# A change to a kernel

A Trainium2 kernel in raw Bass. Each change is traced through the code before it is run; then its result is given, and at the end why.

## The inputs

The reference program's inputs, by name, type and shape:

~~~text
L0_attn_x: float32 [1, 8192, 512]
L0_attn_wq: float32 [512, 512]
L0_attn_bq: float32 [512]
L0_attn_wk: float32 [512, 512]
L0_attn_bk: float32 [512]
L0_attn_wv: float32 [512, 512]
L0_attn_bv: float32 [512]
L0_attn_wbeta: float32 [512, 16]
L0_attn_bbeta: float32 [16]
L0_attn_wo: float32 [512, 512]
L0_attn_bo: float32 [512]
L0_attn_w1: float32 [512, 2048]
L0_attn_b1: float32 [2048]
L0_attn_w2: float32 [2048, 512]
L0_attn_b2: float32 [512]
L0_attn_ln1_scale: float32 [512]
L0_attn_ln2_scale: float32 [512]
L0_ffn_Win: float32 [512, 64]
L0_ffn_bin_: float32 [64]
L0_ffn_W1: float32 [64, 16]
L0_ffn_b1: float32 [64, 16]
L0_ffn_W2: float32 [64, 16]
L0_ffn_b2: float32 [64]
L0_ffn_Wout: float32 [64, 512]
L0_ffn_bout: float32 [512]
~~~

## The kernel

This version passes the check below. Parts that the changes do not touch are left out, as marked.

~~~python
from contextlib import ExitStack
import concourse.bass as bass
import concourse.mybir as mybir
import numpy as np
F32 = mybir.dt.float32
F32R = mybir.dt.float32r
ALU = mybir.AluOpType
ACT = mybir.ActivationFunctionType
AX = mybir.AxisListType
P = 128
D = 512
NF = D // P
HEADS, HD = 16, 32
GROUPS = HEADS // 4
DFF = 2048
NM = DFF // P
TOK = 512
NB = TOK // P
SUP = 1024
CH = 32
NC = SUP // CH
# ... lines 22 to 24 left out
K2, V2, Q2, P2, B2 = range(5)
WIDE = 2 * CH
LN_EPS, RMS_EPS, NORM_EPS = 1e-5, 1e-6, 1e-6
SHORT = {"allow_slow_non_contiguous": True}
C_ID, C_GM, C_BD, C_EYE, C_POW, C_END = 0, 128, 192, 196, 228, 244
# ... lines 30 to 44 left out
KINDS = ("v", "q", "k")
# ... lines 46 to 48 left out
def solver_slots(systems):
    slots = [[] for _ in range(2 * NC * systems)]
    turn = 1200
    for s in range(1, systems):
        steps = [("turn", n, turn) for n in range(GROUPS)]
        for j in range(1, CH - 1):
            w = 3 * (CH - 1 - j) * j + 64
            steps += [("mul", j, w), ("add", j, w)]
        steps += [("back", n, turn) for n in range(GROUPS)]
        begin, end = max(0, 2 * (NC * (s - 1) - 8)), 2 * (NC * s - 8)
        share = sum(w for _, _, w in steps) / (end - begin - 1)
        credit, at = 0, 0
        for half in range(begin, end):
            credit += share
            while at < len(steps) and (credit > 0 or half == end - 1):
                credit -= steps[at][2]
                slots[half].append((s, *steps[at][:2]))
                at += 1
    return slots
def macaron(nc, a, consts, out, x1_d, z_d, heads_d, lt_d):
    T = a["L0_attn_x"].shape[1]
    NT, NS = T // TOK, T // SUP
    CHUNKS = NS * NC
    NBLK = T // P
# ... lines 73 to 87 left out
    def heads(b):
        return b.rearrange("p h j -> p (h j)")
    with ExitStack() as top:
        def sems(names):
            return [top.enter_context(nc.semaphore(n)) for n in names.split()]
        def sbuf(stack, name, shape, dt=F32):
            return stack.enter_context(nc.sbuf_tensor(name, shape, dt))
        bank = [top.enter_context(nc.psum_tensor(f"bank{i}", [P, 512], F32)) for i in range(8)]
        cst = sbuf(top, "cst", [P, C_END])
        win = sbuf(top, "win", [P, NF, P])
        wout = sbuf(top, "wout", [P, D])
        w1t = sbuf(top, "w1t", [P, 8])
        b1t = sbuf(top, "b1t", [P, 8])
        w2t = sbuf(top, "w2t", [P, 8])
# ... lines 102 to 107 stand in the diff
        eye = cst[:, C_EYE:C_POW]
        neg_half, pos_half = cst[:, C_POW:C_POW + 4], cst[:, C_POW + 8:C_POW + 9]
        d_par, o_zb2, a_half, v_fold, done1, done2 = sems("d_par o_zb2 a_half v_fold done1 done2")
        PAR = 16 * 15
        d_x, d_x1, (p_win, p_wout) = sems("d_x0 d_x1"), sems("d_s0 d_s1"), sems("p_win p_wout")
        d_stage = sems(" ".join(f"d_stage{i}" for i in range(8)))
        STAGED2 = 32
        STAGED3 = [48] * 4 + [16] * 4
        with ExitStack() as st:
# ... lines 117 to 133 left out
            bias = {n: sbuf(st, f"b{n}", [P, GROUPS]) for n in KINDS}
# ... lines 135 to 137 left out
            X = [sbuf(st, f"X{i}", [P, NB, D]) for i in range(2)]
            Y = [sbuf(st, f"Y{i}", [P, NB, D]) for i in range(2)]
            xT1 = sbuf(st, "xT", [P, NF, TOK])
            hT1 = sbuf(st, "hT_hi", [P, NF, TOK], F32R), sbuf(st, "hT_lo", [P, NF, TOK], F32R)
            relu1 = [sbuf(st, f"relu{i}", [P, TOK]) for i in range(2)]
# ... lines 143 to 150 stand in the diff
                   for n in KINDS for k in range(NF)]
        d_w1, d_k, d_v, d_q, d_b, d_p, d_lts = sems("d_w d_k d_v d_q d_b d_p d_lts")
        SMALL1 = 16 * 9
        p_xt, p_ht, p_proj, p_gram = sems("p_xt p_ht p_proj p_gram")
        a_y0, a_y1, a_xT, a_hi, a_relu, a_ev, a_sq, a_whi, a_wb = sems(
            "a_y0 a_y1 a_xT a_hi a_relu a_ev a_sq a_whi a_wb")
        v_bn0, v_ag0, v_nm0, v_xb, v_g, v_x1, v_bn1, v_ag1, v_nm1, v_ri, v_h, v_lo = sems(
            "v_bn0 v_ag0 v_nm0 v_xb v_g v_x1 v_bn1 v_ag1 v_nm1 v_ri v_h v_lo")
        v_bs, v_V, v_K, v_nrm, v_rn, v_kn, v_KT, v_kbT, v_lt, v_P, v_wbc, v_wb, v_wlo = sems(
            "v_bs v_V v_K v_nrm v_rn v_kn v_KT v_kbT v_lt v_P v_wbc v_wb v_wlo")
        o_z, o_rs0, o_rs1, o_ri, o_bg, o_pow, o_kb = sems("o_z o_rs0 o_rs1 o_ri o_bg o_pow o_kb")
# ... lines 162 to 165 left out
        def sp_project(e):
            def load_x(t):
                i = t % 2
                if t >= 2:
                    e.wait_ge(d_x1[i], 16 * (t // 2))
                    e.wait_ge(a_y1, 4 * (t - 1))
                e.dma_start(X[i][:, :, :], x_v[t]).then_inc(d_x[i], 16)
            def store_x1(t):
                e.wait_ge(v_x1, 4 * t + 4)
                e.dma_start(x1_v[t], X[t % 2][:, :, :]).then_inc(d_x1[t % 2], 16)
            def slot(t, k):
                return heads_d[t * TC:(t + 1) * TC, :, k, :].rearrange("c p x -> p c x")
# ... lines 178 to 182 left out
            def store_q(t):
                e.wait_ge(a_ev, 13 * t + PROJ_AT["q", 3] + 1)
                e.dma_start(slot(t, Q2), chunked(qk[:, 0, :, :, :])).then_inc(d_q, 16)
# ... lines 186 to 188 left out
            def store_b(t):
                e.wait_ge(o_kb, 4 * t + 4)
                e.dma_start(slot(t, B2), chunked(kbuf[:, :, :, :])).then_inc(d_b, 16)
            def store_gram(t):
# ... lines 193 to 195 left out
                e.dma_start(slot(t, P2), chunked(pb[:, :, :, :])).then_inc(d_p, 16)
# ... lines 197 to 232 left out
        def pe_project(e):
# ... lines 234 to 237 left out
            def turn_x(t, f):
                bk = X_BANK[f]
                e.wait_ge(a_y0, 4 * t + 4)
# ... lines 241 to 268 left out
            def project(t, j):
# ... lines 270 to 276 left out
                for f in range(NF):
# ... lines 278 to 280 left out
                    m = product(e, bank[bk][:, :], (w[0][:, f, c], w[1][:, f, c]),
# ... lines 282 to 284 left out
            def gram(t, n):
# ... lines 286 to 290 left out
                for i in range(4):
                    for h in range(4):
                        r, c = slice(32 * h, 32 * h + 32), 4 * (n % 4) + i
                        m = e.matmul(bank[bk][r, i * WIDE:(i + 1) * WIDE].rearrange("p (s i) -> p s i", s=2),
# ... lines 295 to 307 left out
            for t in range(NT):
# ... lines 309 to 326 left out
                for what, n in TURNS:
                    if what == "g":
                        gram(t, n)
                    elif what == "h" and t + 1 < NT:
                        turn_h(t + 1, n)
                    elif what == "x" and t + 2 < NT:
                        turn_x(t + 2, n)
            for n in range(4, 16):
                gram(NT - 1, n)
        def act_project(e):
            def norm0(t, b):
                i = t % 2
# ... lines 339 to 353 stand in the diff
                    e.wait_ge(p_win, t)
                e.activation(xT1[:, f, :], bank[X_BANK[f]][:, :], ACT.Copy).then_inc(a_xT, 1)
            def h_turned(t, f):
                e.wait_ge(p_ht, 4 * t + f + 1)
# ... lines 358 to 362 left out
                e.activation(hT1[0][:, f, :], bank[H_BANK[f]][:, :], ACT.Copy,
                             scale=ln1[:, f:f + 1]).then_inc(a_hi, 1)
            def relus(t, *hs):
                for h in hs:
# ... lines 367 to 372 left out
                    e.activation(relu1[h % 2][:, :], bank[WIN_BANK][:, :], ACT.Relu, bias=b1t[:, h:h + 1],
                                 scale=w1t[:, h:h + 1]).then_inc(a_relu, 1)
            def evict(t, j):
# ... lines 376 to 379 left out
                if kind == "b":
                    if t:
                        proj_free(t, j)
                    e.activation(proj[slot][:, :], bank[bk][:, :], ACT.Sigmoid,
                                 bias=bbeta[:, 0:1]).then_inc(a_ev, 1)
                elif kind == "v":
                    proj_free(t, j)
                    e.activation(proj[slot][:, :], bank[bk][:, :], ACT.Identity,
                                 bias=bias[kind][:, g4:g4 + 1]).then_inc(a_ev, 1)
                elif kind == "q":
# ... lines 390 to 392 left out
                    e.activation(qk[:, 0, :, g4, :], blocks(bank[bk][:, :]), ACT.Identity,
                                 bias=bias[kind][:, g4:g4 + 1]).then_inc(a_ev, 1)
                else:
                    if t:
                        e.wait_ge(p_gram, 16 * (t - 1) + 4 * g4 + 4)
                    elif g4 == 0:
                        e.wait_ge(v_wb, 1)
                    e.activation(rawk[:, :, g4, :], blocks(bank[bk][:, :]), ACT.Identity,
                                 bias=bias[kind][:, g4:g4 + 1]).then_inc(a_ev, 1)
            def proj_free(t, j):
# ... lines 403 to 408 left out
                elif m >= 0:
# ... lines 410 to 416 left out
            def split(i):
                e.wait_ge(d_stage[i % 8], 16 * (i // 8 + 1))
                e.activation(pieces1[i][1], stage1[i % 8], ACT.Copy).then_inc(a_whi, 1)
# ... lines 420 to 431 left out
            e.activation(wout[:, :], wout[:, :], ACT.Copy, scale=0.5).then_inc(a_half, 1)
            e.activation(boutb[:, :], boutb[:, :], ACT.Copy, scale=0.5).then_inc(a_half, 1)
# ... lines 434 to 439 left out
            e.activation(wp["b"][0][:, :, :], wbeta, ACT.Copy).then_inc(a_wb, 1)
# ... lines 441 to 462 left out
            for t in range(NT):
# ... lines 464 to 503 left out
                for what, n in TURNS:
                    if what == "h" and t + 1 < NT:
                        h_turned(t + 1, n)
                    elif what == "x" and t + 2 < NT:
                        x_turned(t + 2, n)
            square(NT - 1, 3)
        def dve_project(e):
            def stats0(t, b):
                e.wait_ge(d_x[t % 2], 16 * (t // 2 + 1))
                e.bn_stats(stats1[0][:, b, :], X[t % 2][:, b, :]).then_inc(v_bn0, 1)
            def mean0(t):
                e.wait_ge(v_bn0, 4 * t + 4)
                if t:
                    e.wait_ge(a_y0, 4 * t)
                for b in range(NB):
                    m = e.bn_aggr(mv1[0][:, b, :], stats1[0][:, b, :])
# ... lines 520 to 526 stand in the diff
                e.wait_ge(a_y0, 4 * t + b + 1)
                if t == 0 and b == 0:
                    e.wait_ge(a_half, 2)
                e.tensor_tensor(X[i][:, b, :], X[i][:, b, :], boutb[:, :], ALU.add).then_inc(v_xb, 1)
            def sums(t, *hs):
                g = g1[t % 2]
                for h in hs:
                    e.wait_ge(a_relu, 8 * t + h + 1)
                    if h == 0:
                        if t >= 2:
                            e.wait_ge(p_wout, 4 * (t - 1))
                        e.tensor_scalar(g[:, :], relu1[0][:, :], w2t[:, 0:1], b2t[:, 0:1],
                                        ALU.mult, ALU.add).then_inc(v_g, 1)
                    else:
                        e.wait_ge(v_g, 8 * t + h)
                        e.scalar_tensor_tensor(g[:, :], relu1[h % 2][:, :], w2t[:, h:h + 1], g[:, :],
                                               ALU.mult, ALU.add).then_inc(v_g, 1)
            def add_ffn(t):
                for b in range(NB):
                    e.wait_ge(p_wout, 4 * t + b + 1)
                    e.wait_ge(v_xb, 4 * t + b + 1)
                    e.tensor_tensor(X[t % 2][:, b, :], bank[6 + b % 2][:, :], X[t % 2][:, b, :],
                                    ALU.add).then_inc(v_x1, 1)
            def stats_x1(t, b):
                e.wait_ge(v_x1, 4 * t + 4)
                e.bn_stats(stats1[1][:, b, :], X[t % 2][:, b, :]).then_inc(v_bn1, 1)
            def mean1(t):
                e.wait_ge(v_bn1, 4 * t + 4)
                if t:
                    e.wait_ge(v_h, 4 * t)
                for b in range(NB):
# ... lines 558 to 567 stand in the diff
                e.tensor_scalar(ri[:, :], ri[:, :], RMS_EPS, None, ALU.add).then_inc(v_ri, 1)
            def scale_h(t, b):
                e.wait_ge(a_y1, 4 * t + b + 1)
                if b == 0:
                    e.wait_ge(o_ri, t + 1)
                e.tensor_scalar(Y[t % 2][:, b, :], Y[t % 2][:, b, :], ri[:, b:b + 1], None,
                                ALU.mult).then_inc(v_h, 1)
            def h_low(t, f):
                e.wait_ge(a_hi, 4 * t + f + 1)
                e.scalar_tensor_tensor(hT1[1][:, f, :], bank[H_BANK[f]][:, :], ln1[:, f:f + 1], hT1[0][:, f, :],
                                       ALU.mult, ALU.subtract).then_inc(v_lo, 1)
# ... lines 579 to 595 left out
            def norms(t, g4):
                e.wait_ge(a_sq, 4 * t + g4 + 1)
                e.tensor_reduce(nrm[:, g4 * TC:(g4 + 1) * TC], sq[:, :, :], AX.X, ALU.add).then_inc(v_nrm, 1)
            def scale_k(t, g4):
                u, n = slice(g4 * TC, (g4 + 1) * TC), 4 * t + g4
                K = kb2[t % 2][:, :, g4, :]
                e.wait_ge(o_pow, n + 1)
                e.tensor_scalar(nrm[:, u], nrm[:, u], NORM_EPS, None, ALU.add).then_inc(v_rn, 1)
# ... lines 604 to 606 left out
                e.tensor_tensor(K, K, rn[:, u].unsqueeze(2).broadcast_to([P, TC, HD]), ALU.mult).then_inc(v_kn, 1)
# ... lines 608 to 614 left out
            def mask(t, n):
                g4, c = n // 4, slice(4 * (n % 4), 4 * (n % 4) + 4)
                gb = bank[6 + n % 2][:, 0:4 * WIDE].rearrange("p (u s i) -> p u s i", s=2, i=CH)
# ... lines 618 to 621 left out
                e.tensor_tensor(ltb[:, c, g4, :], gb[:, :, 1, :], gmask[:, 0:1, :].broadcast_to([P, 4, CH]),
                                ALU.mult).then_inc(v_lt, 1)
                e.tensor_tensor(pb[:, c, g4, :], gb[:, :, 0, :], gmask[:, 1:2, :].broadcast_to([P, 4, CH]),
                                ALU.mult).then_inc(v_P, 1)
            def split(i):
                e.wait_ge(a_whi, i + 1)
                e.tensor_tensor(pieces1[i][2], stage1[i % 8], pieces1[i][1], ALU.subtract).then_inc(v_wlo, 1)
            e.wait_ge(d_par, PAR)
            e.scalar_tensor_tensor(b1t[:, :], w1t[:, :], bint[:, 0:1], b1t[:, :],
                                   ALU.mult, ALU.add).then_inc(v_fold, 1)
# ... lines 632 to 679 left out
            for t in range(NT):
# ... lines 681 to 764 left out
                for what, n in TURNS:
                    if what == "g":
                        mask(t, n)
                    elif what == "h" and t + 1 < NT:
# ... lines 769 to 775 left out
            turn_kb(NT - 1, 3)
            for n in range(12, 16):
                mask(NT - 1, n)
# ... lines 779 to 796 stand in the diff
            def betas(t):
                e.wait_ge(v_bs, t + 1)
                if t >= 2:
                    e.wait_ge(o_kb, 4 * (t - 1))
                e.tensor_copy(bg1[t % 2][:, :, :], bs[:, :, 0:GROUPS]).then_inc(o_bg, 1)
            def root(t, g4):
                e.wait_ge(v_nrm, 4 * t + g4 + 1)
                u = slice(g4 * TC, (g4 + 1) * TC)
                e.tensor_tensor(nrm[:, u], nrm[:, u], pos_half.broadcast_to([P, TC]), ALU.pow).then_inc(o_pow, 1)
            def beta_k(t, g4):
# ... lines 807 to 813 left out
                e.tensor_tensor(kbuf[:, :, g4, :], kb2[t % 2][:, :, g4, :],
                                bg1[t % 2][:, :, g4:g4 + 1].broadcast_to([P, TC, HD]), ALU.mult).then_inc(o_kb, 1)
# ... lines 816 to 843 left out
        with ExitStack() as st:
            wo = sbuf(st, "wo_hi", [P, NF, D], F32R), sbuf(st, "wo_lo", [P, NF, D], F32R)
            bo = sbuf(st, "bo", [P, D])
            ringA = sbuf(st, "ringA", [P, 4, 3, P])
            ringB = sbuf(st, "ringB", [P, 4, 3, P])
            lt = sbuf(st, "lt", [P, NC, GROUPS, CH])
            xt = [sbuf(st, f"xt{i}", [P, NC, GROUPS, CH]) for i in range(2)]
            sysf = sbuf(st, "sysf", [P, GROUPS, CH * (CH + 1)])
            tmp = sbuf(st, "tmp", [P, GROUPS, 16 * 15])
            nR = [sbuf(st, f"nR{i}", [P, GROUPS, CH]) for i in range(2)]
            de = [sbuf(st, f"de{i}", [P, GROUPS, HD]) for i in range(2)]
            sT = [sbuf(st, f"sT{i}", [P, GROUPS, HD]) for i in range(2)]
# ... lines 856 to 865 stand in the diff
        sysb = sysf[:, :, 0:CH * CH].rearrange("p n (i j) -> p n i j", i=CH)
# ... lines 867 to 882 stand in the diff
            return bank[B_OUT[q % 2]][:, 0:2 * P].rearrange("p (n t) -> p n t", n=GROUPS)
        def sp_delta(e):
            def load_system(s):
                if s:
                    e.wait_ge(v_turn, 4 * s)
                e.dma_start(lt[:, :, :, :], lt_d[s]).then_inc(d_lt, 16)
            def load_a(c):
                if c >= 4:
                    e.wait_ge(p_R, c - 3)
                if c % NC == 0:
                    e.wait_ge(v_back, 4 * (c // NC) + 4)
                e.dma_start(ringA[:, c % 4, RK:RV + 1, :], heads_d[c, :, K2:V2 + 1, :]).then_inc(d_A[c % 4], 16)
                e.dma_start(ringA[:, c % 4, RX, :],
                            xt[(c // NC) % 2][:, c % NC, :, :].rearrange("p n i -> p (n i)")).then_inc(d_A[c % 4], 16)
# ... lines 897 to 909 stand in the diff
                e.wait_ge(v_z, 8 * blk + 16)
                e.dma_start(z_d[blk * P:(blk + 1) * P, :], zb[blk % 2][:, :]).then_inc(d_z[blk % 2], 16)
            load_system(0)
# ... lines 913 to 915 left out
            load_system(1)
            for c in range(4):
                load_b(c)
# ... lines 919 to 936 stand in the diff
                    for h in range(4):
                        r = slice(32 * h, 32 * h + 32)
                        m = e.matmul(out[r, n, :], lhsT[r, n, :], rhs[r, n, :], start=first and n == 0, stop=True,
                                     skip_group_check=True)
                return m
            def split(b):
                return b.rearrange("p (n d) -> p n d", n=GROUPS)
            def place(j):
                return split(bank[B_DELTA[j // 2]][:, j % 2 * P:(j % 2 + 1) * P])
            def outputs(j):
# ... lines 947 to 953 stand in the diff
            def out_state(j):
                tiles(outputs(j), sT[j % 2], split(ringB[:, j, RQ, :]), j % 2 == 0)
            def state(j, first=False):
                tiles(split(bank[B_STATE][:, 0:P]), split(ringB[:, j, RB, :]), de[j % 2], first).then_inc(p_state, 1)
            def out_delta(j):
                tiles(outputs(j), de[j % 2], split(ringB[:, j, RP, :]), False).then_inc(p_o, 1)
            def out_product(ks):
                for k in ks:
                    f, (x, y) = k // 3, ((0, 0), (0, 1), (1, 0))[k % 3]
                    m = e.matmul(bank[B_WO][:, :], oh[x][:, f, :], wo[y][:, f, :], start=k == 0, stop=k == 11)
                    if k == 11:
                        m.then_inc(p_wo, 1)
            e.wait_ge(done1, 5)
            for j in range(2):
                e.wait_ge(d_A[j], 32)
                ahead(j)
            for j in range(4):
                if j:
                    e.wait_ge(a_state, 2 * j)
                else:
# ... lines 974 to 1053 stand in the diff
                e.wait_ge(p_delta, c + 1)
                e.activation(heads(de[c % 2][:, :, :]), bank[B_DELTA[(c // 2) % 2]][:, c % 2 * P:(c % 2 + 1) * P],
                             ACT.Copy).then_inc(a_delta, 2)
            def state(c):
                e.wait_ge(p_state, c + 1)
                e.activation(heads(sT[(c + 1) % 2][:, :, :]), bank[B_STATE][:, 0:P], ACT.Copy).then_inc(a_state, 2)
            def high(q):
                e.wait_ge(p_o, 2 * q + 2)
                if q >= 2:
                    e.wait_ge(p_wo, q // 2)
# ... lines 1064 to 1074 stand in the diff
                e.activation(wo[0][:, k, :], stage2[k], ACT.Copy).then_inc(a_wohi, 1)
            keys(0)
            for c in range(CHUNKS):
                blk, at = divmod(c, 4)
# ... lines 1079 to 1092 stand in the diff
                    e.wait_ge(d_lt, 16 * (s + 1))
                if s:
                    e.wait_ge(v_back, 4 * (s - 1) + n + 1)
                e.transpose(sysb[:, n, :, :], lt[:, :, n, :].rearrange("p c i -> p i c")).then_inc(v_turn, 1)
            def back(s, n):
                e.wait_ge(v_sol, SOLVES * (s + 1))
                if n == 0:
                    e.wait_ge(o_sol, (SOLVES + 1) * (s + 1))
                    if s >= 2:
                        for j in range(4):
                            e.wait_ge(d_A[j], 32 * (NC // 4) * (s - 1))
                e.transpose(xt[s % 2][:, :, n, :].rearrange("p c i -> p i c"), sysb[:, n, :, :]).then_inc(v_back, 1)
            def solve(s, kind, j):
                rows, n = CH - 1 - j, SOLVES * s + 2 * (j - 1)
                N = sysb[:, 0:3, :, :]
                tt = tmp[:, 0:3, 0:rows * j].rearrange("p n (i k) -> p n i k", i=rows)
                if kind == "mul":
                    if j == 1:
                        e.wait_ge(v_turn, 4 * s + 4)
                    else:
                        e.wait_ge(v_sol, n)
                    e.tensor_tensor(tt, N[:, :, j + 1:CH, j:j + 1].broadcast_to([P, 3, rows, j]),
                                    N[:, :, j:j + 1, 0:j].broadcast_to([P, 3, rows, j]), ALU.mult).then_inc(v_sol, 1)
                else:
                    e.wait_ge(v_sol, n + 1)
                    e.tensor_tensor(N[:, :, j + 1:CH, 0:j], N[:, :, j + 1:CH, 0:j], tt, ALU.add).then_inc(v_sol, 1)
            def solver(c, half):
                for s, kind, j in SLOTS[2 * c + half]:
                    if kind == "turn":
                        turn(s, j)
                    elif kind == "back":
                        back(s, j)
                    else:
                        solve(s, kind, j)
# ... lines 1127 to 1152 stand in the diff
                solve(0, "mul", j)
                solve(0, "add", j)
            for n in range(GROUPS):
                back(0, n)
            for k in range(NF):
                e.wait_ge(a_wohi, k + 1)
# ... lines 1159 to 1175 stand in the diff
        def pool_delta(e):
            def solve(s, kind, j):
                rows, n = CH - 1 - j, (SOLVES + 1) * s + 2 * j - 1
                N = sysb[:, 3, :, :]
                tt = tmp[:, 3, 0:rows * j].rearrange("p (i k) -> p i k", i=rows)
                if kind == "mul":
                    if j == 1:
                        e.wait_ge(v_turn, 4 * s + 4)
                        e.memset(diagonal, 1.0).then_inc(o_sol, 1)
                    else:
                        e.wait_ge(o_sol, n)
                    e.tensor_tensor(tt, N[:, j + 1:CH, j:j + 1].broadcast_to([P, rows, j]),
                                    N[:, j:j + 1, 0:j].broadcast_to([P, rows, j]), ALU.mult).then_inc(o_sol, 1)
                else:
                    e.wait_ge(o_sol, n + 1)
                    e.tensor_tensor(N[:, j + 1:CH, 0:j], N[:, j + 1:CH, 0:j], tt, ALU.add).then_inc(o_sol, 1)
            def solver(c, half):
# ... lines 1193 to 1206 stand in the diff
                if blk == 0:
                    e.wait_ge(d_bo, 16)
                e.tensor_tensor(zb[i][:, :], zb[i][:, :], bo[:, :], ALU.add).then_inc(o_yb, 1)
            e.wait_ge(done1, 5)
            e.memset(sT[0][:, :, :], 0.0).then_inc(o_s0, 1)
            for j in range(1, CH - 1):
                solve(0, "mul", j)
# ... lines 1214 to 1225 stand in the diff
            b1m = sbuf(st, "b1m", [P, NM])
            ln2 = sbuf(st, "ln2", [P, NF])
            b2b = sbuf(st, "b2b", [P, D])
            hT3 = sbuf(st, "h2_hi", [P, NF, TOK], F32R), sbuf(st, "h2_lo", [P, NF, TOK], F32R)
# ... lines 1230 to 1243 left out
        for n in range(4):
            c = slice(n * D, (n + 1) * D)
# ... lines 1246 to 1249 left out
        d_H, d_w3 = sems("d_H d_w3")
        SMALL3 = 16 * 3
        p_ht3, p_xt3, p_up, p_down = sems("p_ht3 p_xt3 p_up p_down")
        a_whi3, a_ss, a_hi3, a_xT3, a_gl, a_gh, a_y3, a_relu3 = sems(
            "a_whi3 a_ss a_hi3 a_xT3 a_gl a_gh a_y3 a_relu3")
        v_wlo3, v_ms, v_hs, v_lo3, v_gl, v_x2, v_bn3, v_ag3, v_nm3, v_g3, v_o = sems(
            "v_wlo3 v_ms v_hs v_lo3 v_gl v_x2 v_bn3 v_ag3 v_nm3 v_g3 v_o")
        o_ms, o_zx, o_sb, o_rs3, o_xb3 = sems("o_ms o_zx o_sb o_rs3 o_xb3")
        def sp_dense(e):
# ... lines 1259 to 1264 left out
            def load_x1(t):
                e.wait_ge(p_ht3, 4 * t + 4)
                if t:
                    e.wait_ge(p_xt3, 4 * t)
                e.dma_start(H[:, :, :], x1_v[t]).then_inc(d_H, 16)
# ... lines 1270 to 1280 left out
            for t in range(NT):
                load_x1(t)
# ... lines 1283 to 1379 left out
        def act_dense(e):
# ... lines 1381 to 1389 left out
            def h_turned(t, f):
# ... lines 1391 to 1396 left out
                e.activation(hT3[0][:, f, :], bank[6 + f % 2][:, :], ACT.Copy, scale=ln2[:, f:f + 1]).then_inc(a_hi3, 1)
            def gelu(t, m):
# ... lines 1399 to 1402 left out
                e.activation(gl[k][:, :], bank[k][:, :], ACT.Gelu_apprx_tanh, bias=b1m[:, m:m + 1]).then_inc(a_gl, 1)
# ... lines 1404 to 1406 left out
                e.activation(gh[k][0][:, :], gl[k][:, :], ACT.Copy).then_inc(a_gh, 1)
            def normalize(t, b):
                if b == 0:
                    e.wait_ge(v_nm3, t + 1)
                    if t + 1 < NT:
                        e.wait_ge(p_ht3, 4 * (t + 1) + 4)
                    e.wait_ge(o_zx, 4 * t + 4)
                e.activation(H[:, b, :], Z[t % 2][:, b, :], ACT.Identity, bias=nm3[:, b:b + 1],
                             scale=rs3[:, b:b + 1]).then_inc(a_y3, 1)
            def x_turned(t, f):
# ... lines 1417 to 1422 left out
                e.activation(xT3[:, f, :], bank[6 + f % 2][:, :], ACT.Copy).then_inc(a_xT3, 1)
            def relus(t, *hs):
                for h in hs:
# ... lines 1426 to 1429 left out
                    e.activation(relu3[h % 2][:, :], bank[6][:, :], ACT.Relu, bias=b1t[:, h:h + 1],
                                 scale=w1t[:, h:h + 1]).then_inc(a_relu3, 1)
            def split(i):
                e.wait_ge(d_stage[i % 8], STAGED3[i % 8] + 16 * (i // 8 + 1))
                e.activation(pieces3[i][1], stage3[i % 8], ACT.Copy).then_inc(a_whi3, 1)
# ... lines 1435 to 1471 left out
        def dve_dense(e):
# ... lines 1473 to 1504 left out
            def shift(t):
                e.wait_ge(o_rs3, 2 * t + 2)
                e.scalar_tensor_tensor(nm3[:, :], mv3[:, :, 0], -1.0, rs3[:, :], ALU.mult, ALU.mult).then_inc(v_nm3, 1)
# ... lines 1508 to 1523 left out
            def split(i):
                e.wait_ge(a_whi3, i + 1)
                e.tensor_tensor(pieces3[i][2], stage3[i % 8], pieces3[i][1], ALU.subtract).then_inc(v_wlo3, 1)
# ... lines 1527 to 1568 left out
        def pool_dense(e):
# ... lines 1570 to 1582 left out
            def deviation(t):
                e.wait_ge(v_ag3, t + 1)
                if t:
                    e.wait_ge(a_y3, 4 * t)
                e.tensor_scalar(rs3[:, :], mv3[:, :, 1], LN_EPS, None, ALU.add).then_inc(o_rs3, 1)
                e.wait_ge(o_rs3, 2 * t + 1)
                e.tensor_tensor(rs3[:, :], rs3[:, :], neg_half, ALU.pow).then_inc(o_rs3, 1)
# ... lines 1590 to 1654 left out
def kernel(**inputs):
# ... lines 1656 to 1669 left out
    T = shape[1]
# ... lines 1671 to 1673 left out
    heads_d = nc.dram_tensor("heads_scratch", (T // CH, P, 5, GROUPS * CH), f32).ap()
# ... lines 1675 to 1678 left out
~~~

## The check

Each version is built for the chip and then run in the instruction-level simulator with its race detector on. The run must end, and the outputs must be finite and agree with the reference within bounds. A version can fail by a data race, a semaphore race, a deadlock, NaN or inf, wrong values, a read of memory that it has not written, or a refusal by the build. The simulator fills memory that was never written with NaN and refuses most reads of bytes that still belong to an earlier tile. The race detector takes semaphore waits and drains, with what follows from them, as order. Queue order serves between TensorE's matmuls and transposes, except in the row-tile case below; on another engine it does not order a compute instruction's write after an earlier compute instruction's read, whatever the distance. It also counts as data races, when nothing orders them, two engines on one PSUM bank and 32-partition quadrant, reads included; two matmuls from different row tiles of one tiling mode into one bank and quadrant; and two Pool instructions in which different Q7 cores both read or both write the same 16 partitions, the cores being counted from each operand's start partition. A wait on an engine's compute instruction covers its earlier compute instructions. Most reads of SBUF or PSUM bytes last written under another tensor's name are refused, padding included.

## Change 1, to the kernel above

~~~diff
--- before.py
+++ after.py
@@ -102,6 +102,8 @@
         bint = sbuf(top, "bint", [P, 1])
         b2t = sbuf(top, "b2t", [P, 1])
         boutb = sbuf(top, "boutb", [P, D])
+        rs_x1 = sbuf(top, "rs_x1", [P, NBLK])
+        nm_x1 = sbuf(top, "nm_x1", [P, NBLK])
         ident = cst[:, C_ID:C_GM]
         gmask = cst[:, C_GM:C_BD].rearrange("p (s i) -> p s i", s=2)
         bdmask = cst[:, C_BD:C_EYE]
@@ -143,8 +145,8 @@
             g1 = [sbuf(st, f"g{i}", [P, TOK]) for i in range(2)]
             stats1 = [sbuf(st, f"stats{i}", [P, NB, 6]) for i in range(2)]
             mv1 = [sbuf(st, f"mv{i}", [P, NB, 2]) for i in range(2)]
-            rs1 = [sbuf(st, f"rs{i}", [P, NB]) for i in range(2)]
-            nm1 = [sbuf(st, f"nm{i}", [P, NB]) for i in range(2)]
+            rs1 = sbuf(st, "rs", [P, NB])
+            nm1 = sbuf(st, "nm", [P, NB])
             ri = sbuf(st, "ri", [P, NB])
             proj = [sbuf(st, f"proj{i}", [P, TOK]) for i in range(2)]
         pieces1 = [(a[f"L0_attn_w{n}"][k * P:(k + 1) * P, :], wp[n][0][:, k, :], wp[n][1][:, k, :])
@@ -339,15 +341,15 @@
                 e.wait_ge(v_nm0, t + 1)
                 if t >= 2 and b == 0:
                     e.wait_ge(p_ht, 4 * (t - 1))
-                e.activation(Y[i][:, b, :], X[i][:, b, :], ACT.Identity, bias=nm1[0][:, b:b + 1],
-                             scale=rs1[0][:, b:b + 1]).then_inc(a_y0, 1)
+                e.activation(Y[i][:, b, :], X[i][:, b, :], ACT.Identity, bias=nm1[:, b:b + 1],
+                             scale=rs1[:, b:b + 1]).then_inc(a_y0, 1)
             def norm1(t, b):
                 i = t % 2
                 e.wait_ge(v_nm1, t + 1)
                 if b == 0:
                     e.wait_ge(p_xt, 4 * t + 4)
-                e.activation(Y[i][:, b, :], X[i][:, b, :], ACT.Identity, bias=nm1[1][:, b:b + 1],
-                             scale=rs1[1][:, b:b + 1]).then_inc(a_y1, 1)
+                e.activation(Y[i][:, b, :], X[i][:, b, :], ACT.Identity, bias=nm_x1[:, NB * t + b:NB * t + b + 1],
+                             scale=rs_x1[:, NB * t + b:NB * t + b + 1]).then_inc(a_y1, 1)
             def x_turned(t, f):
                 e.wait_ge(p_xt, 4 * t + f + 1)
                 if t and f == 0:
@@ -520,7 +522,7 @@
                 m.then_inc(v_ag0, 1)
             def shift0(t):
                 e.wait_ge(o_rs0, 2 * t + 2)
-                e.scalar_tensor_tensor(nm1[0][:, :], mv1[0][:, :, 0], -1.0, rs1[0][:, :],
+                e.scalar_tensor_tensor(nm1[:, :], mv1[0][:, :, 0], -1.0, rs1[:, :],
                                        ALU.mult, ALU.mult).then_inc(v_nm0, 1)
             def add_bout(t, b):
                 i = t % 2
@@ -558,10 +560,11 @@
                     m = e.bn_aggr(mv1[1][:, b, :], stats1[1][:, b, :])
                 m.then_inc(v_ag1, 1)
             def shift1(t):
+                u = slice(NB * t, NB * t + NB)
                 e.wait_ge(o_rs1, 2 * t + 2)
-                e.scalar_tensor_tensor(nm1[1][:, :], mv1[1][:, :, 0], -1.0, rs1[1][:, :],
+                e.scalar_tensor_tensor(nm_x1[:, u], mv1[1][:, :, 0], -1.0, rs_x1[:, u],
                                        ALU.mult, ALU.mult).then_inc(v_nm1, 1)
-                e.tensor_tensor(ri[:, :], rs1[1][:, :], rs1[1][:, :], ALU.mult).then_inc(v_ri, 1)
+                e.tensor_tensor(ri[:, :], rs_x1[:, u], rs_x1[:, u], ALU.mult).then_inc(v_ri, 1)
                 e.wait_ge(v_ri, 3 * t + 1)
                 e.tensor_tensor(ri[:, :], ri[:, :], mv1[1][:, :, 1], ALU.mult).then_inc(v_ri, 1)
                 e.wait_ge(v_ri, 3 * t + 2)
@@ -779,18 +782,17 @@
         def pool_project(e):
             def deviation0(t):
                 e.wait_ge(v_ag0, t + 1)
-                e.tensor_scalar(rs1[0][:, :], mv1[0][:, :, 1], LN_EPS, None, ALU.add).then_inc(o_rs0, 1)
+                e.tensor_scalar(rs1[:, :], mv1[0][:, :, 1], LN_EPS, None, ALU.add).then_inc(o_rs0, 1)
                 e.wait_ge(o_rs0, 2 * t + 1)
                 if t == 0:
                     e.wait_ge(d_par, PAR)
-                e.tensor_tensor(rs1[0][:, :], rs1[0][:, :], neg_half, ALU.pow).then_inc(o_rs0, 1)
+                e.tensor_tensor(rs1[:, :], rs1[:, :], neg_half, ALU.pow).then_inc(o_rs0, 1)
             def deviation1(t):
+                u = slice(NB * t, NB * t + NB)
                 e.wait_ge(v_ag1, t + 1)
-                if t:
-                    e.wait_ge(a_y1, 4 * t)
-                e.tensor_scalar(rs1[1][:, :], mv1[1][:, :, 1], LN_EPS, None, ALU.add).then_inc(o_rs1, 1)
+                e.tensor_scalar(rs_x1[:, u], mv1[1][:, :, 1], LN_EPS, None, ALU.add).then_inc(o_rs1, 1)
                 e.wait_ge(o_rs1, 2 * t + 1)
-                e.tensor_tensor(rs1[1][:, :], rs1[1][:, :], neg_half, ALU.pow).then_inc(o_rs1, 1)
+                e.tensor_tensor(rs_x1[:, u], rs_x1[:, u], neg_half, ALU.pow).then_inc(o_rs1, 1)
             def inverse(t):
                 e.wait_ge(v_ri, 3 * t + 3)
                 e.tensor_tensor(ri[:, :], ri[:, :], neg_half, ALU.pow).then_inc(o_ri, 1)
@@ -856,10 +858,6 @@
             oh = sbuf(st, "oT_hi", [P, GROUPS, P], F32R), sbuf(st, "oT_lo", [P, GROUPS, P], F32R)
             x1b = [sbuf(st, f"x1b{i}", [P, D]) for i in range(2)]
             zb = [sbuf(st, f"zb{i}", [P, D]) for i in range(2)]
-            stat2 = [sbuf(st, f"stat2{i}", [P, 6]) for i in range(2)]
-            mv2 = [sbuf(st, f"mv2{i}", [P, 2]) for i in range(2)]
-            rs2 = [sbuf(st, f"rs2{i}", [P, 1]) for i in range(2)]
-            nm2 = [sbuf(st, f"nm2{i}", [P, 1]) for i in range(2)]
         stage2 = [b[:, :] for b in x1b + zb]
         RK, RV, RX = range(3)
         RQ, RP, RB = range(3)
@@ -867,16 +865,15 @@
         diagonal = sysf[:, :, :].rearrange("p n (i x) -> p n i x", x=CH + 1)[:, :, :, 0]
         SLOTS = solver_slots(NS)
         SOLVES = 2 * (CH - 2)
-        B_WO, B_R, B_DELTA, B_STATE, B_OUT = 0, (1, 3), (4, 5), 6, (7, 2)
+        B_WO, B_R, B_DELTA, B_STATE, B_OUT = 0, 1, (4, 5), 6, (7, 2)
         d_bo, d_lt = sems("d_bo d_lt")
         d_A, d_B = sems("d_A0 d_A1 d_A2 d_A3"), sems("d_B0 d_B1 d_B2 d_B3")
         d_x1b, d_z = sems("d_xb0 d_xb1"), sems("d_z0 d_z1")
         p_R, p_delta, p_state, p_o, p_wo = sems("p_R p_delta p_state p_o p_wo")
         a_wohi, a_R0, a_delta, a_state, a_y2, a_ohi = sems(
             "a_wohi a_R0 a_delta a_state a_y2 a_ohi")
-        v_wolo, v_turn, v_sol, v_back, v_olo, v_bn2, v_ag2, v_nm2, v_z = sems(
-            "v_wolo v_turn v_sol v_back v_olo v_bn2 v_ag2 v_nm2 v_z")
-        o_s0, o_sol, o_rs2, o_yb = sems("o_s0 o_sol o_rs2 o_yb")
+        v_wolo, v_turn, v_sol, v_back, v_olo, v_z = sems("v_wolo v_turn v_sol v_back v_olo v_z")
+        o_s0, o_sol, o_yb = sems("o_s0 o_sol o_yb")
         def pair_half(b, q):
             return b[:, :, q % 2 * 2 * CH:(q % 2 + 1) * 2 * CH]
         def pair_bank(q):
@@ -897,13 +894,12 @@
             def load_b(c):
                 if c >= 4:
                     e.wait_ge(p_o, c - 3)
-                e.dma_start(ringB[:, c % 4, RQ, :], heads_d[c, :, Q2, :]).then_inc(d_B[c % 4], 16)
-                e.dma_start(ringB[:, c % 4, RP:RB + 1, :], heads_d[c, :, P2:B2 + 1, :]).then_inc(d_B[c % 4], 16)
+                e.dma_start(ringB[:, c % 4, :, :], heads_d[c, :, Q2:B2 + 1, :]).then_inc(d_B[c % 4], 16)
             def load_x1(blk):
                 i = blk % 2
                 if blk >= 2:
                     e.wait_ge(a_y2, blk - 1)
-                else:
+                elif blk == 0:
                     e.wait_ge(v_wolo, 4)
                 e.dma_start(x1b[i][:, :], x1_d[blk * P:(blk + 1) * P, :]).then_inc(d_x1b[i], 16)
             def store_z(blk):
@@ -919,18 +915,31 @@
             for c in range(6):
                 load_a(c)
             load_x1(0)
-            for c in range(CHUNKS + 9):
-                blk, at = divmod(c, 4)
+            load_x1(1)
+            for blk in range(NBLK + 1):
+                c = 4 * blk
+                if c % NC == 0 and c // NC + 2 < NS:
+                    load_system(c // NC + 2)
                 if c + 6 < CHUNKS:
                     load_a(c + 6)
                 if c + 4 < CHUNKS:
                     load_b(c + 4)
-                if c % NC == 0 and c // NC + 2 < NS:
-                    load_system(c // NC + 2)
-                if at == 0 and 0 <= blk - 2 < NBLK:
+                if c + 7 < CHUNKS:
+                    load_a(c + 7)
+                if blk >= 2:
                     store_z(blk - 2)
-                if at == 3 and blk + 1 < NBLK:
+                if 1 <= blk and blk + 1 < NBLK:
                     load_x1(blk + 1)
+                if c + 5 < CHUNKS:
+                    load_b(c + 5)
+                    load_b(c + 6)
+                if c + 8 < CHUNKS:
+                    load_a(c + 8)
+                if c + 7 < CHUNKS:
+                    load_b(c + 7)
+                if c + 9 < CHUNKS:
+                    load_a(c + 9)
+            store_z(NBLK - 1)
         def pe_delta(e):
             def tiles(out, lhsT, rhs, first):
                 for n in range(GROUPS):
@@ -947,7 +956,7 @@
                 return pair_bank(j // 2)[:, :, j % 2 * CH:(j % 2 + 1) * CH]
             def ahead(j):
                 tiles(place(j), split(ringA[:, j, RX, :]), split(ringA[:, j, RV, :]), j % 2 == 0)
-                tiles(split(bank[B_R[j % 2]][:, 0:P]), split(ringA[:, j, RK, :]), split(ringA[:, j, RX, :]),
+                tiles(split(bank[B_R][:, j * P:(j + 1) * P]), split(ringA[:, j, RK, :]), split(ringA[:, j, RX, :]),
                       True).then_inc(p_R, 1)
             def delta(j):
                 tiles(place(j), nR[j % 2], sT[j % 2], False).then_inc(p_delta, 1)
@@ -974,80 +983,104 @@
                     e.wait_ge(o_s0, 1)
                     e.wait_ge(a_R0, 1)
                 delta(j)
-                e.wait_ge(d_B[j], 32)
+                e.wait_ge(d_B[j], 16)
                 out_state(j)
+                if j == 0:
+                    e.wait_ge(d_A[2], 32)
+                    ahead(2)
+                if j == 3:
+                    e.wait_ge(d_A[0], 64)
+                    ahead(0)
                 e.wait_ge(a_delta, 2 * j + 2)
                 state(j, j == 0)
                 out_delta(j)
-                e.wait_ge(d_A[(j + 2) % 4], 32 if j < 2 else 64)
-                ahead((j + 2) % 4)
-            with e.register("now") as now, e.register("out") as out, e.register("here") as here, \
-                    e.register("next") as next_:
+                if j == 0:
+                    e.wait_ge(d_A[3], 32)
+                    ahead(3)
+                if j == 3:
+                    e.wait_ge(d_A[1], 64)
+                    ahead(1)
+            with e.register("now") as now, e.register("out") as out, e.register("slot_a") as slot_a, \
+                    e.register("next_a") as next_a, e.register("slot_b") as slot_b:
                 e.reg_mov(now, 8)
                 e.reg_mov(out, 4)
-                e.reg_mov(here, 64)
-                e.reg_mov(next_, 96)
+                e.reg_mov(slot_a, 64)
+                e.reg_mov(next_a, 96)
+                e.reg_mov(slot_b, 32)
                 with nc.Fori(1, NBLK - 1, 1, engines=bass.OrderedEngineSet([mybir.EngineType.PE]),
                              hint_back_edge=True, head_slot={mybir.EngineType.PE: 0}):
                     for j in range(4):
-                        e.wait_ge(d_B[j], here)
                         e.wait_ge(a_state, now)
                         e.reg_add(now, now, 1)
                         delta(j)
+                        e.wait_ge(d_B[j], slot_b)
                         if j == 0:
                             e.wait_ge(v_olo, out)
                             e.reg_add(out, out, 4)
+                        elif j == 3:
+                            e.reg_add(slot_b, slot_b, 16)
+                        else:
+                            e.reg_add(now, now, 0)
                         out_state(j)
-                        if j == 1:
+                        if j == 0:
+                            e.wait_ge(d_A[2], slot_a)
+                            e.wait_ge(d_A[3], slot_a)
+                            e.reg_add(slot_a, slot_a, 32)
+                            ahead(2)
+                        elif j == 2:
+                            out_product(range(4, 8))
+                        elif j == 3:
+                            e.wait_ge(d_A[0], next_a)
+                            e.wait_ge(d_A[1], next_a)
+                            e.reg_add(next_a, next_a, 32)
+                            ahead(0)
+                        e.wait_ge(a_delta, now)
+                        e.reg_add(now, now, 1)
+                        state(j)
+                        out_delta(j)
+                        if j == 0:
+                            ahead(3)
+                        elif j == 1:
                             e.wait_ge(v_olo, out)
                             e.wait_ge(v_z, out)
                             e.reg_add(out, out, 4)
                             out_product(range(0, 4))
-                        if j == 2:
+                        elif j == 2:
                             out_product(range(8, 12))
-                        if j < 2:
-                            e.wait_ge(d_A[j + 2], here)
                         else:
-                            e.wait_ge(d_A[j - 2], next_)
-                        e.wait_ge(a_delta, now)
-                        e.reg_add(now, now, 1)
-                        state(j)
-                        out_delta(j)
-                        if j == 1:
-                            out_product(range(4, 8))
-                        if j == 3:
-                            e.reg_add(here, here, 32)
-                            e.reg_add(next_, next_, 32)
-                        ahead((j + 2) % 4)
+                            ahead(1)
             for j in range(4):
                 c = CHUNKS - 4 + j
                 e.wait_ge(a_state, 2 * c)
                 delta(j)
-                e.wait_ge(d_B[j], 32 * NBLK)
+                e.wait_ge(d_B[j], 16 * NBLK)
                 if j == 0:
                     e.wait_ge(v_olo, 2 * c - 4)
                 out_state(j)
-                if j == 1:
+                if j == 0:
+                    e.wait_ge(d_A[2], 32 * NBLK)
+                    ahead(2)
+                elif j == 2:
+                    out_product(range(4, 8))
+                e.wait_ge(a_delta, 2 * c + 2)
+                state(j)
+                out_delta(j)
+                if j == 0:
+                    e.wait_ge(d_A[3], 32 * NBLK)
+                    ahead(3)
+                elif j == 1:
                     e.wait_ge(v_olo, 2 * c - 2)
                     e.wait_ge(v_z, 2 * c - 2)
                     out_product(range(0, 4))
-                if j == 2:
+                elif j == 2:
                     out_product(range(8, 12))
-                e.wait_ge(a_delta, 2 * c + 2)
-                state(j)
-                out_delta(j)
-                if j == 1:
-                    out_product(range(4, 8))
-                if j < 2:
-                    e.wait_ge(d_A[j + 2], 32 * NBLK)
-                    ahead(j + 2)
             e.wait_ge(v_olo, 2 * CHUNKS)
             e.wait_ge(v_z, 2 * CHUNKS)
             out_product(range(12))
         def act_delta(e):
             def keys(c):
                 e.wait_ge(p_R, c + 1)
-                m = e.activation(heads(nR[c % 2][:, :, :]), bank[B_R[c % 2]][:, 0:P], ACT.Copy, scale=-1.0)
+                m = e.activation(heads(nR[c % 2][:, :, :]), bank[B_R][:, c % 4 * P:(c % 4 + 1) * P], ACT.Copy, scale=-1.0)
                 if c == 0:
                     m.then_inc(a_R0, 1)
             def delta(c):
@@ -1064,11 +1097,11 @@
                 e.activation(pair_half(oh[0], q), pair_bank(q), ACT.Copy).then_inc(a_ohi, 1)
             def normalize(blk):
                 i = blk % 2
-                e.wait_ge(v_nm2, blk + 1)
+                e.wait_ge(d_x1b[i], 16 * (blk // 2 + 1))
                 if blk >= 2:
                     e.wait_ge(d_z[i], 16 * (blk // 2))
-                e.activation(zb[i][:, :], x1b[i][:, :], ACT.Identity, bias=nm2[i][:, 0:1],
-                             scale=rs2[i][:, 0:1]).then_inc(a_y2, 1)
+                e.activation(zb[i][:, :], x1b[i][:, :], ACT.Identity, bias=nm_x1[:, blk:blk + 1],
+                             scale=rs_x1[:, blk:blk + 1]).then_inc(a_y2, 1)
             e.wait_ge(done1, 5)
             for k in range(NF):
                 e.wait_ge(d_stage[k], STAGED2 + 16)
@@ -1079,14 +1112,15 @@
                 delta(c)
                 if c + 1 < CHUNKS:
                     keys(c + 1)
+                if at == 0 and blk:
+                    high(2 * blk - 1)
+                if at == 3:
+                    high(2 * blk)
                 state(c)
-                if at == 0 and c:
-                    high(c // 2 - 1)
-                if at == 1:
-                    normalize(blk)
-                if at == 2:
-                    high(c // 2 - 1)
+                if at == 0 and blk:
+                    normalize(blk - 1)
             high(CHUNKS // 2 - 1)
+            normalize(NBLK - 1)
         def dve_delta(e):
             def turn(s, n):
                 if n == 0:
@@ -1127,26 +1161,13 @@
             def low(q):
                 e.wait_ge(a_ohi, q + 1)
                 e.tensor_tensor(pair_half(oh[1], q), pair_bank(q), pair_half(oh[0], q), ALU.subtract).then_inc(v_olo, 4)
-            def statistics(blk):
-                i = blk % 2
-                e.wait_ge(d_x1b[i], 16 * (blk // 2 + 1))
-                e.bn_stats(stat2[i][:, :], x1b[i][:, :]).then_inc(v_bn2, 1)
-                e.wait_ge(v_bn2, blk + 1)
-                if blk >= 2:
-                    e.wait_ge(a_y2, blk - 1)
-                e.bn_aggr(mv2[i][:, :], stat2[i][:, :]).then_inc(v_ag2, 1)
-            def shift(blk):
-                i = blk % 2
-                e.wait_ge(o_rs2, 2 * blk + 2)
-                e.scalar_tensor_tensor(nm2[i][:, :], mv2[i][:, 0:1], -1.0, rs2[i][:, :],
-                                       ALU.mult, ALU.mult).then_inc(v_nm2, 1)
             def add_out(blk):
                 i = blk % 2
                 e.wait_ge(p_wo, blk + 1)
                 e.wait_ge(o_yb, blk + 1)
                 e.tensor_tensor(zb[i][:, :], bank[B_WO][:, :], zb[i][:, :], ALU.add).then_inc(v_z, 8)
             e.wait_ge(done1, 5)
-            e.memset(stat2[0][:, :], 0.0).then_inc(v_z, 8)
+            e.memset(tmp[:, 0, 0:1], 0.0).then_inc(v_z, 8)
             for n in range(GROUPS):
                 turn(0, n)
             for j in range(1, CH - 1):
@@ -1159,17 +1180,13 @@
                 e.tensor_tensor(wo[1][:, k, :], stage2[k], wo[0][:, k, :], ALU.subtract).then_inc(v_wolo, 1)
             for c in range(CHUNKS):
                 blk, at = divmod(c, 4)
-                if at == 0:
-                    statistics(blk)
-                    if c:
-                        low(c // 2 - 1)
-                if at == 2:
-                    low(c // 2 - 1)
-                if at == 3 and blk:
-                    add_out(blk - 1)
+                if at == 0 and blk:
+                    low(2 * blk - 1)
+                if at == 3:
+                    low(2 * blk)
+                    if blk:
+                        add_out(blk - 1)
                 solver(c, 0)
-                if at == 0:
-                    shift(blk)
                 solver(c, 1)
             low(CHUNKS // 2 - 1)
             add_out(NBLK - 1)
@@ -1193,14 +1210,6 @@
                 for s, kind, j in SLOTS[2 * c + half]:
                     if kind in ("mul", "add"):
                         solve(s, kind, j)
-            def deviation(blk):
-                i = blk % 2
-                e.wait_ge(v_ag2, blk + 1)
-                if blk >= 2:
-                    e.wait_ge(a_y2, blk - 1)
-                e.tensor_scalar(rs2[i][:, :], mv2[i][:, 1:2], LN_EPS, None, ALU.add).then_inc(o_rs2, 1)
-                e.wait_ge(o_rs2, 2 * blk + 1)
-                e.tensor_tensor(rs2[i][:, :], rs2[i][:, :], neg_half[:, 0:1], ALU.pow).then_inc(o_rs2, 1)
             def add_bo(blk):
                 i = blk % 2
                 e.wait_ge(a_y2, blk + 1)
@@ -1214,12 +1223,11 @@
                 solve(0, "add", j)
             for c in range(CHUNKS):
                 blk, at = divmod(c, 4)
-                if at == 0:
-                    deviation(blk)
-                if at == 2:
-                    add_bo(blk)
+                if at == 1 and blk:
+                    add_bo(blk - 1)
                 solver(c, 0)
                 solver(c, 1)
+            add_bo(NBLK - 1)
         with ExitStack() as st:
             w1 = sbuf(st, "w1_hi", [P, NF, DFF], F32R), sbuf(st, "w1_lo", [P, NF, DFF], F32R)
             w2 = sbuf(st, "w2_hi", [P, NM, D], F32R), sbuf(st, "w2_lo", [P, NM, D], F32R)
~~~

### Trace

1. Hunks in order.
   - Top-level `rs_x1`, `nm_x1` [P, NBLK] are added. `rs1`, `nm1` become single tensors.
   - `norm1`, `shift1`, `deviation1` move to column slices `NB * t ...`. The `a_y1` wait in `deviation1` goes.
   - `stat2`, `mv2`, `rs2`, `nm2` and the semaphores `v_bn2 v_ag2 v_nm2 o_rs2` go.
   - `B_R` changes from banks `(1, 3)` to bank `1`, with column `j * P` per slot.
   - `load_b` becomes one DMA, so `d_B` rises by 16 per chunk. `load_x1(1)` drops its `v_wolo` wait. The SP loop now goes by block.
   - The PE schedule moves `ahead`, `out_product` and the d_A/d_B waits, with registers `slot_a`, `next_a`, `slot_b`.
   - `keys` reads bank 1 at `c % 4 * P`. `normalize` uses the saved statistics, one block later.
   - DVE and Pool lose the statistics, and `low`, `add_bo` move. The first `v_z` memset now writes `tmp`.

2. Saved statistics. Pool writes `rs_x1[:, u]`, raises `o_rs1`, waits `2 * t + 1`, then applies the power. DVE `shift1` waits `o_rs1` at `2 * t + 2` and writes `nm_x1[:, u]`; ACT `norm1` waits `v_nm1` at `t + 1`. The removed `a_y1` wait guarded the reuse of one `rs1[1]` buffer by the next t. Each t now owns columns 4t to 4t+3, so that reuse is gone. `mv1[1]` is rewritten in `mean1` behind `v_h >= 4 * t`, which follows `o_ri` and therefore the reads. The second phase reads these under the same name, after its `done1` wait; the code raising `done1` is left out.

3. `load_b`. The scratch order is K2, V2, Q2, P2, B2 = 0..4 and the ring order is RQ, RP, RB = 0..2, so `Q2:B2+1` fills all three planes in order. Per slot, `d_B` is 16 for block 0, and `slot_b` gives 32 in block 1. It rises by 16 after the j = 3 wait, and the tail asks for `16 * NBLK`. All counts agree.

4. d_A counts. Each load gives 32. The prologue waits 32 for slots 2 and 3 and 64 for slots 0 and 1 of block 1. In block 1, `slot_a` = 64 serves slots 2 and 3 (second load) and `next_a` = 96 serves slots 0 and 1 (third load). The tail waits `32 * NBLK` on slots 2 and 3. These are consistent.

5. Could SP deadlock? In iteration blk, `load_a(c + 6)` needs p_R c+3 and `load_a(c + 7)` needs c+4; both are met by `ahead(2)` and `ahead(3)` at j = 0 on data already loaded. `load_x1(blk + 1)` needs `a_y2 >= blk`, that is `normalize(blk - 1)`, after ACT `state(4blk)`, which asks for nothing still queued behind it. At c = 0, `load_system(2)` waits v_turn 8. With a share near 919 per half the four turns of system 1 fall in halves 0 to 3, before any DVE wait on `a_ohi`. No cycle appears.

6. Output path. Block 1, j = 0 waits v_olo 4 (`low(0)`, DVE c = 3); j = 1 waits 8 (`low(1)`, c = 4) and v_z 8 (the memset). `high(2)` at c = 7 waits p_wo 1, given by `out_product(range(8, 12))` at j = 2 of block 1. `normalize(0)` runs at c = 4, `add_bo(0)` at Pool c = 5 and `add_out(0)` at DVE c = 7. The chain advances.

7. The `tmp` memset: the first DVE `mul` writing `tmp` waits on v_turn, raised by later DVE instructions than the memset, so the memset is covered.

8. Accumulation bits in bank 1: each `ahead` has `start` at n = 0 in each quadrant, clearing the bits of the whole bank there, and n = 1..3 then overwrite. No group accumulates over another in this bank, so other columns keep their data.

9. Is bank 1 ever read by ACT while PE writes it? In the prologue, PE runs `ahead(0)`, which raises p_R to 1, then waits `d_A[1]` at 32 and runs `ahead(1)`, whose second `tiles` writes bank 1, columns 128 to 255, in all four quadrants. ACT `keys(0)` waits only `e.wait_ge(p_R, c + 1)`, that is 1, and reads bank 1, columns 0 to 127, on all partitions. Before `ahead(1)` the PE queue has no wait on ACT's `keys(0)`; `a_R0` is waited for only later, at j = 0 before `delta(0)`. Does `d_A[1]` order it? `load_a(1)` has neither of its conditional waits (c < 4, c % NC not 0), and nothing on its queue before it needs `keys(0)`. So no line orders the read and the write. The Trainium skill's PSUM page says two engines on one bank and quadrant collide even at disjoint columns. Formerly these were banks 1 and 3.

10. Steady state, j = 0, chunk c. On entry p_R is already c+2, from `ahead(0)` and `ahead(1)` in the previous j = 3. After `delta(j)`, ACT may run its `delta(c)` and then `keys(c + 1)`, which needs only p_R c+2. PE meanwhile goes through `out_state` to `ahead(2)`, writing bank 1 before its `a_delta` wait. `ahead(3)` follows that wait, but `a_delta` is raised before `keys(c + 1)`, so it covers nothing of the read. The next ordering is `a_state` at j = 1, after both writes. The same holds at j = 3 for `ahead(0)` and `ahead(1)`. The conflict recurs in every block.

11. B_DELTA for comparison: `ahead(2)` clears bank 5, whose last ACT read was `delta(c - 1)`, covered by the `a_state` wait at j = 0. `ahead(0)` at j = 3 starts bank 4, whose reads ended with `delta(c - 2)`. That bank stays ordered.

12. Weighing. Semaphore counts, ring planes and saved statistics hold, and no deadlock shows. The bank conflict on bank 1 is unordered from the very first chunk, on every schedule, and recurs in every block. The race detector should report a PE write against an ACT read of that bank, so the forecast is a data race.

Verdict before the run: it fails with a data race (chance of passing: 4 in 100).

### Result

The version failed with a data race.

~~~text
PsumBankConflict: PSUM bank conflict (core 0): PE WRITE(bank1) and the earlier Activation READ(bank1) both use PSUM bank 1, partitions 0-31, and nothing orders them: the earlier instruction is Activation instruction #691 and engine PE is only synchronized with Activation instructions through #686.
Prior Instruction I-3854 : ACT Activation wait:S[p_R]>=1 out=[dt.float32@nR0_set:[[128, 128], [1, 128]]] in=[dt.float32@bank1_set:[[512, 128], [1, 128]], 0, -1, 0] func=ActivationFunctionType.Copy  update:S[a_R0]++1
Current Instruction I-28022 :  PE Matmult out=[dt.float32@bank1_set+128:[[512, 32], [1, 32]]] in=[dt.float32@ringA_set+640:[[1536, 32], [1, 32]], dt.float32@ringA_set+384:[[1536, 32], [1, 32]]] start_tensor_calc=True stop_tensor_calc=True tile_size=(32, 32) tile_position=(0, 0) 
~~~

## Trying a fix

Steps 9 and 10 found this fault. Activation #691 is `keys(0)`, reading `bank1_set` from column 0; PE's Matmult at `bank1_set+128`, with `ringA_set+384` and `+640`, is `ahead(1)`; PE covers Activation only through #686. Repair: slot 1 needs its own bank; slots 0, 2 and 3 can share.

~~~diff
--- before.py
+++ after.py
@@ -866,5 +866,5 @@
         SLOTS = solver_slots(NS)
         SOLVES = 2 * (CH - 2)
-        B_WO, B_R, B_DELTA, B_STATE, B_OUT = 0, 1, (4, 5), 6, (7, 2)
+        B_WO, B_R, B_DELTA, B_STATE, B_OUT = 0, (1, 3, 1, 1), (4, 5), 6, (7, 2)
         d_bo, d_lt = sems("d_bo d_lt")
         d_A, d_B = sems("d_A0 d_A1 d_A2 d_A3"), sems("d_B0 d_B1 d_B2 d_B3")
@@ -957,5 +957,5 @@
             def ahead(j):
                 tiles(place(j), split(ringA[:, j, RX, :]), split(ringA[:, j, RV, :]), j % 2 == 0)
-                tiles(split(bank[B_R][:, j * P:(j + 1) * P]), split(ringA[:, j, RK, :]), split(ringA[:, j, RX, :]),
+                tiles(split(bank[B_R[j]][:, j * P:(j + 1) * P]), split(ringA[:, j, RK, :]), split(ringA[:, j, RX, :]),
                       True).then_inc(p_R, 1)
             def delta(j):
@@ -1081,5 +1081,5 @@
             def keys(c):
                 e.wait_ge(p_R, c + 1)
-                m = e.activation(heads(nR[c % 2][:, :, :]), bank[B_R][:, c % 4 * P:(c % 4 + 1) * P], ACT.Copy, scale=-1.0)
+                m = e.activation(heads(nR[c % 2][:, :, :]), bank[B_R[c % 4]][:, c % 4 * P:(c % 4 + 1) * P], ACT.Copy, scale=-1.0)
                 if c == 0:
                     m.then_inc(a_R0, 1)
~~~

At j = 0, `ahead(2)` and `ahead(3)` write bank 1 while `keys(c + 1)` may read bank 3; at j = 3, `ahead(1)` writes bank 3 while `keys(c + 1)` may read bank 1. Earlier reads are covered by `a_R0` or the `a_state` wait. Bank 3 is otherwise free in this phase. `ahead(3)` clears slot 2's bits before its read, but leaves its data. Left-out lines and faults hidden behind the first remain the risk; a pass is likely. Chance of passing: 86 in 100.

The patched version passed the check.

The run confirms that the patched version passes; it was not run on a chip. The three hunks cure the fault: where no wait orders `ahead(1)`, `ahead(2)` or `ahead(3)` against a key read, the two now use different banks. The patch adds no wait and keeps the early `ahead` calls, but gives up having all four slots in one bank. Another place, not tried here, is the PE order: the prologue `a_R0` wait before `ahead(1)`, and the later writes after waits covering the reads.

## Why change 1 failed

The skill's PSUM page and the message give the rule: bank and quadrant count, so disjoint columns do not help. The kernel before the change had `(1, 3)`, so adjacent chunks used different banks.

A chip can be harmed too: the same page says an overlapping TensorE write and ScalarE read raises `PSUM_COLLISION`, status 1004, and that colliding readers mostly get wrong data. Whether this pair overlaps on silicon was not run.

The trace in hindsight. The forecast before the first run was right. Step 9 decided it; its claim about the SP queue before `load_a(1)` passed over left-out lines, and the message settles that nothing there ordered the pair.

Step 10 is false in part: "The same holds at j = 3 for `ahead(0)` and `ahead(1)`". With c the block's first chunk, the last read before `ahead(0)`, `keys(c + 3)`, precedes `state(c + 2)`, which the j = 3 `a_state` wait covers. The next read, `keys(c + 4)`, needs `p_R` c+5, raised only by the last matmul of `ahead(0)`. Only `ahead(1)` races there. This is part of why slot 0 can share bank 1 with slots 2 and 3 in the patched version. The j = 0 part holds by the code; no run shows it alone.

The share near 919, the turns in halves 0 to 3, and the `d_A`, `d_B`, `p_R`, `v_olo` values recount correctly.

To carry over. When a change merges two alternating PSUM banks into column ranges of one, check that waits or drains order every TensorE write to that bank against the other engines' accesses before and after it, in any column of the same quadrants, starting with the prologue.
